# A change to a kernel

A Trainium2 kernel in raw Bass. Each change is traced through the code before it is run; then its result is given, and at the end why.

## The inputs

From the reference program:

~~~python
kernel_name = 'mk_adj_resnorm_d2_adj_r2_fd17ea'
_drawn_inputs = setup_inputs
def setup_inputs(seed: int=0):
    np.random.seed(seed)
    _w = jnp.asarray
    def _rec_inputs():
        import jax
        import jax.numpy as jnp
        _gk = jax.random.key(seed)
        x = -0.000125 + 0.9999 * jax.random.normal(jax.random.fold_in(_gk, 1), (8, 1024, 256), jnp.float32)
        _a = jax.random.bernoulli(jax.random.fold_in(_gk, 2), 0.00390625, (1024, 1024))
        _af = _a.astype(jnp.float32)
        adj = _af
        return (x, adj)
    x, adj = _rec_inputs()
    def _L0_gnn_setup():
        import jax, jax.numpy as jnp
        import numpy as np
        ALPHA = 0.2
        key = jax.random.key(seed)
        k0, k1, k2, k3 = jax.random.split(key, 4)
        B, N, C, F = (64, 512, 256, 256)
        x = jax.random.normal(k0, (B, N, C), dtype=jnp.float32)
        W = jax.random.normal(k1, (C, F), dtype=jnp.float32) * (1.414 / np.sqrt(C + F))
        a = jax.random.normal(k2, (2 * F, 1), dtype=jnp.float32) * (1.414 / np.sqrt(2 * F + 1))
        beta = jnp.ones((1,), dtype=jnp.float32)
        mask = (jax.random.uniform(k3, (N, N)) < 0.3).astype(jnp.float32)
        return {'x': x, 'W': W, 'a': a, 'beta': beta, 'mask': mask}
    _L0_gnn_all = _L0_gnn_setup()
    _L0_gnn_in = {k: v for k, v in _L0_gnn_all.items() if k in ('W', 'a', 'beta')}
    del _L0_gnn_all
    def _L1_gnn_setup():
        import jax, jax.numpy as jnp
        import numpy as np
        B, N, F_IN, F_OUT = (16, 1024, 256, 256)
        key = jax.random.key(seed)
        k1, k2, k3 = jax.random.split(key, 3)
        x = jax.random.normal(k1, (B, N, F_IN), dtype=jnp.float32)
        adj = jax.random.uniform(k2, (N, N), dtype=jnp.float32)
        bound = np.sqrt(6.0 / F_OUT)
        weight = jax.random.uniform(k3, (F_IN, F_OUT), dtype=jnp.float32, minval=-bound, maxval=bound)
        bias = jnp.zeros((F_OUT,), dtype=jnp.float32)
        return {'x': x, 'adj': adj, 'weight': weight, 'bias': bias}
    _L1_gnn_all = _L1_gnn_setup()
    _L1_gnn_in = {k: v for k, v in _L1_gnn_all.items() if k in ('weight', 'bias')}
    del _L1_gnn_all
    return {'x': x, 'adj': adj, 'L0_gnn_W': _L0_gnn_in['W'], 'L0_gnn_a': _L0_gnn_in['a'], 'L0_gnn_beta': _L0_gnn_in['beta'], 'L1_gnn_weight': _L1_gnn_in['weight'], 'L1_gnn_bias': _L1_gnn_in['bias']}
def setup_inputs(seed=0):
    import zlib
    import numpy as np
    out = dict(_drawn_inputs(seed))
    spreads = {'L1_gnn_bias': (0.0, 0.1)}
    factors = {'L0_gnn_a': 6.23}
    for name, (base, spread) in spreads.items():
        noise = np.random.default_rng([zlib.crc32(name.encode()), seed]).standard_normal(out[name].shape)
        drawn = base * np.exp(spread * noise) if base else spread * noise
        out[name] = jnp.asarray(drawn.astype(out[name].dtype))
    for name, factor in factors.items():
        out[name] = (out[name] * factor).astype(out[name].dtype)
    return out
~~~

## The kernel

This version passes the check below. Parts that the changes do not touch are left out, as marked.

~~~python
from contextlib import ExitStack
import concourse.bass as bass
import concourse.mybir as mybir
F32 = mybir.dt.float32
F32R = mybir.dt.float32r
ALU = mybir.AluOpType
ACT = mybir.ActivationFunctionType
AXX = mybir.AxisListType.X
P = 128
B, N, D = 8, 1024, 256
T = N // P
C = D // P
NT = B * T
PAIRS = T // 2
HALF = T // 2 * P
# ... lines 16 to 23 stand in the diff
        def sb(name, shape, dt=F32):
            return ctx.enter_context(nc.sbuf_tensor(name, shape, dt))
        def pb(name):
# ... lines 27 to 32 stand in the diff
        w0_hi = sb("w0_hi", [P, C, D], F32R)
        w0_lo = sb("w0_lo", [P, C, D], F32R)
        w1_hi = sb("w1_hi", [P, C, D], F32R)
        w1_lo = sb("w1_lo", [P, C, D], F32R)
        ident = sb("ident", [P, P])
        beta_ident = sb("beta_ident", [P, P])
        bias_bc = sb("bias_bc", [P, D])
        beta_bc = sb("beta_bc", [P, 1])
# ... lines 41 to 47 stand in the diff
        rest_any = sb("rest_any", [P, T])
# ... lines 49 to 92 stand in the diff
        bank_mix = pb("bank_mix")
        bank_acc = [pb(f"bank_acc{i}") for i in range(4)]
        x_in = [sem(f"x_in{s}") for s in range(XS // 2)]
        out_done = [sem(f"out_done{s}") for s in range(XS // 2)]
        xT_in = [sem(f"xT_in{q}") for q in range(2)]
        adj_in = [sem(f"adj_in{t}") for t in range(T)]
        adjT_in = [sem(f"adjT_in{k}") for k in range(2)]
# ... lines 100 to 102 left out
        v_done, w0_rounded, w1_rounded, w_split = sem("v_done"), sem("w0_rounded"), sem("w1_rounded"), sem("w_split")
# ... lines 104 to 107 left out
        deg_done, deg_clamped, deg_rooted, dis_ready = (
            sem("deg_done"), sem("deg_clamped"), sem("deg_rooted"), sem("dis_ready"))
        x_rounded, x_split = sem("x_rounded"), sem("x_split")
        h_done, h_rounded, h_split = sem("h_done"), sem("h_rounded"), sem("h_split")
        s_ready, s2row_done, s2b_ready = sem("s_ready"), sem("s2row_done"), sem("s2b_ready")
        z_ready, leaky_done, max_done, negmax_done = (
            sem("z_ready"), sem("leaky_done"), sem("max_done"), sem("negmax_done"))
        exp_done, prob_ready = sem("exp_done"), sem("prob_ready")
        pt_done, pt_rounded, pt_split = sem("pt_done"), sem("pt_rounded"), sem("pt_split")
        att_done, eu_done, em_done, elu_done = sem("att_done"), sem("eu_done"), sem("em_done"), sem("elu_done")
        r_done, stats_done, mv_done, ve_done = sem("r_done"), sem("stats_done"), sem("mv_done"), sem("ve_done")
# ... lines 119 to 126 stand in the diff
        def wait(eng, signal, count):
            if not isinstance(count, int) or count > 0:
                eng.wait_ge(signal, count)
        def live(b, t, shift=0):
            return not isinstance(b, int) or 0 <= T * b + t + shift < NT
        def batch_live(b):
            return not isinstance(b, int) or 0 <= b < B
        def steps(eng, step):
# ... lines 135 to 138 left out
                    for t in range(T):
                        step(b, half, u, t)
# ... lines 141 to 146 stand in the diff
            return (T * u + t + shift) % XS
        def adjT_step(b, t):
            k = T * b + t + 1 if isinstance(b, int) else -1
            return k if 0 <= k < T else None
        def deg_steps(b, t):
            g = T * b + t if isinstance(b, int) else T
# ... lines 153 to 155 left out
        def _(sp):
            def load_xT(b, q):
                m = b * PAIRS + q
                wait(sp, h_done, m - 1)
                sp.dma_start(xT_sb[:, q % 2, :, :], xT[m]).then_inc(xT_in[q % 2], 16)
            def load_x(b, u, q):
                s = slot(u, 2 * q)
                sp.dma_start(x1[:, s:s + 2, :], x[b * PAIRS + q]).then_inc(x_in[s // 2], 16)
            def round_(b, half_before, u):
                for c, q in ((b + 1, 2), (b + 1, 3), (b + 2, 0), (b + 2, 1)):
                    if batch_live(c):
                        load_xT(c, q)
# ... lines 168 to 174 stand in the diff
                    if batch_live(b - 1) and batch_live(b + 1):
                        sp.wait_ge(out_done[s // 2], (half_before + 1) * 16)
                        load_x(b + 1, 1 - u, q)
            load_xT(0, 0)
            sp.dma_start(w0_raw, W0).then_inc(w0_in, 16)
            sp.dma_start(a_bc, a.to_broadcast([P, 2 * D])).then_inc(a_in, 16)
            load_xT(0, 1)
            sp.dma_start(beta_bc[:, :], beta.to_broadcast([P, 1])).then_inc(beta_in, 16)
# ... lines 183 to 207 left out
            with sp.Fori(0, (B - 4) // 2) as i:
# ... lines 209 to 211 left out
                round_(b, (b - 1) // 2, b % 2)
            for s in range(XS // 2):
# ... lines 214 to 246 stand in the diff
                    one = slice(k, k + 1)
                    pool.wait_ge(ve_done, n)
                    pool.tensor_tensor(rstd[:, one], var_eps[:, one], neg_half[:, 0:1], ALU.pow).then_inc(rstd_done, 1)
                    pool.wait_ge(rstd_done, n)
                    pool.tensor_tensor(mean_rstd[:, one], mv[:, k, 0:1], rstd[:, one],
                                       ALU.mult).then_inc(mean_rstd_done, 1)
                    pool.wait_ge(mean_rstd_done, n)
                    pool.tensor_tensor(shift[:, one], mean_rstd[:, one], neg_one[:, 0:1],
# ... lines 255 to 278 stand in the diff
            act.wait_ge(w0_in, 16)
# ... lines 280 to 289 stand in the diff
                    s = slot(u, 2 * q + i)
# ... lines 291 to 296 stand in the diff
                act.wait_ge(s2row_done, b * 2 + i + 1)
                nc.scalar.activation(s2b[:, i * HALF:(i + 1) * HALF], bank_mix[:, :], ACT.Copy).then_inc(s2b_ready, 1)
            for q in range(PAIRS):
                act.wait_ge(h_done, q + 1)
                nc.scalar.activation(h_hi[:, 0, 2 * q:2 * q + 2, :], bank_acc[q][:, :].rearrange(
                    "p (j d) -> p j d", j=2), ACT.Copy).then_inc(h_rounded, 1)
            act.wait_ge(w1_in, 16)
# ... lines 304 to 318 stand in the diff
                    round_h(b + 1, 1 - u, t)
                if batch_live(b + 1) and t == 5:
# ... lines 321 to 337 stand in the diff
                        nc.scalar.activation(pt_hi[:, 4 * i:4 * i + 4, :], bank_pt[i][:, :].rearrange(
                            "p (k q) -> p k q", k=4), ACT.Copy).then_inc(pt_rounded, 1)
                if live(b, t, -1):
                    k, s = (t - 1) % SR, slot(u, t, -1)
                    act.wait_ge(shift_done, n)
                    nc.scalar.activation(x1[:, s, :], x1[:, s, :], ACT.Identity, scale=rstd[:, k:k + 1],
                                         bias=shift[:, k:k + 1]).then_inc(x1_ready, 1)
                if batch_live(b - 1) and t >= 4:
                    normalize_out(b - 1, 1 - u, t - 4)
                if live(b, t, 3):
                    tz = (t + 3) % T
# ... lines 349 to 361 stand in the diff
                    nc.scalar.activation(adjT_raw[k % 2], adjT_lo[:, k, :].bitcast(F32), ACT.Abs,
                                         accum_out=rest_sum[:, k:k + 1]).then_inc(adjT_checked, 1)
            steps(act, step)
        @block.vector
        def _(dve):
            dve.memset(row_max[:, :], 0.0)
            dve.wait_ge(w0_in, 16)
            dve.wait_ge(a_in, 16)
            for c in range(C):
                for j in range(2):
                    last = dve.tensor_tensor_reduce(out=products[:, 2 * c + j, :], in0=w0_raw[:, c, :], in1=a_bc[:, j * D:(j + 1) * D],
                                                    scale=1.0, scalar=0.0, op0=ALU.mult, op1=ALU.add,
                                                    accum_out=v12[:, c, j:j + 1])
            last.then_inc(v_done, 1)
            dve.wait_ge(w0_rounded, 1)
            dve.tensor_tensor(w0_lo[:, :, :], w0_raw, w0_hi[:, :, :].bitcast(F32), ALU.subtract).then_inc(w_split, 1)
# ... lines 378 to 412 stand in the diff
                    k = (t + 2) % ZR
                    dve.wait_ge(z_ready, n + 3)
                    dve.scalar_tensor_tensor(out=score[:, k, :], in0=score[:, k, :], scalar=SLOPE,
                                             in1=score[:, k, :], op0=ALU.mult, op1=ALU.max).then_inc(leaky_done, 1)
                if live(b, t, -1):
                    k = (t - 1) % SR
                    dve.bn_aggr(mv[:, k, :], stats[:, k, :]).then_inc(mv_done, 1)
                    if live(b, t, 2):
                        dve.wait_ge(leaky_done, n + 3)
                    dve.wait_ge(mv_done, n)
                    dve.tensor_scalar(var_eps[:, k:k + 1], mv[:, k, 1:2], EPS, None, ALU.add).then_inc(ve_done, 1)
                if live(b, t, 1):
                    k, m = (t + 1) % SR, (t + 1) % T
                    dve.wait_ge(exp_done, n + 2)
# ... lines 427 to 434 stand in the diff
                    m = (t + 2) % T
                    if isinstance(b, int) and n + 2 < T:
                        dve.wait_ge(adj_in[m], 16)
                    if not live(b, t, -1):
                        dve.wait_ge(leaky_done, n + 3)
                    dve.tensor_tensor_reduce(out=score[:, k % ZR, :], in0=score[:, k % ZR, :], in1=adj_sb[:, m, :],
                                             scale=1.0, scalar=-3.4e38, op0=ALU.mult, op1=ALU.max,
# ... lines 442 to 448 stand in the diff
                                    bank_att[:, D:D + 4].rearrange("p (j v) -> p j v", v=2)).then_inc(s_ready, 1)
                if live(b, t, 2):
                    k = (t + 2) % SR
                    dve.wait_ge(max_done, n + 3)
# ... lines 453 to 459 stand in the diff
                if live(b, t, 1):
                    for i in range(2):
                        dve.wait_ge(pt_rounded, n * 2 + 3 + i)
                        dve.tensor_tensor(pt_lo[:, 4 * i:4 * i + 4, :], bank_pt[i][:, :].rearrange(
                            "p (k q) -> p k q", k=4), pt_hi[:, 4 * i:4 * i + 4, :].bitcast(F32),
# ... lines 465 to 473 stand in the diff
                    dve.bn_stats(stats[:, k, :], x1[:, slot(u, t), :]).then_inc(stats_done, 1)
                if out_pair:
                    for i in range(2):
                        dve.bn_aggr(o_mv[:, i, :], o_stats[:, i, :]).then_inc(omv_done, 1)
# ... lines 478 to 484 stand in the diff
                    dve.tensor_copy(adjT_hi[:, k, :], adjT_raw[k % 2]).then_inc(adjT_rounded, 1)
                    dve.wait_ge(adjT_rounded, k + 1)
                    dve.tensor_tensor(adjT_lo[:, k, :], adjT_raw[k % 2], adjT_hi[:, k, :].bitcast(F32),
                                      ALU.subtract).then_inc(adjT_split, 1)
                for m in deg_steps(b, t):
                    dve.wait_ge(adj_in[m], 16)
                    dve.reduce_sum(deg[:, m:m + 1], adj_sb[:, m, :], AXX).then_inc(deg_done, 1)
                i = deg_group(b, t)
                if i is not None:
                    cols = slice(4 * i, 4 * i + 4)
# ... lines 495 to 498 left out
                if i is not None:
                    cols = slice(4 * i, 4 * i + 4)
                    dve.wait_ge(deg_rooted, i + 1)
                    dve.tensor_tensor(dis[:, cols], dis[:, cols], deg_pos[:, cols], ALU.mult).then_inc(dis_ready, 1)
                if isinstance(b, int) and T * b + t == T - 1:
# ... lines 504 to 506 left out
                    dve.reduce_max(rest_max[:, :], bank_mix[0:1, 0:T], AXX).then_inc(rest_max_done, 1)
                    dve.wait_ge(rest_max_done, 1)
                    dve.tensor_scalar(need_rest[:, :], rest_max[:, :], 0.0, None, ALU.is_gt).then_inc(need_rest_ready, 1)
# ... lines 510 to 519 stand in the diff
            dve.wait_ge(beta_in, 16)
            dve.tensor_scalar(beta_ident[:, :], ident[:, :], beta_bc[:, :], None, ALU.mult).then_inc(beta_done, 1)
            steps(dve, step)
        @block.tensor
        def _(pe):
            def product(bank, lhs, rhs, pieces, first=True, last=True, skip=False):
                passes = [(l, r, p) for p in pieces for l, r in ((0, 0), (0, 1), (1, 0))]
                for j, (l, r, p) in enumerate(passes):
# ... lines 528 to 542 stand in the diff
                    at = s_at + 2 * j
                    for c in range(C):
                        pe.matmul(bank_s[:, at:at + 2], xT_sb[:, q % 2, c, cols], v12[:, c, :],
# ... lines 546 to 552 stand in the diff
            def s2_rows(b, par, i):
                if i == 0:
                    pe.wait_ge(s_ready, b * PAIRS + PAIRS)
                for j in range(4):
                    mm = pe.transpose(bank_mix[:, j * P:(j + 1) * P],
                                      s12[:, par, 4 * i + j, 1:2].to_broadcast([P, P]), ident[:, :])
                mm.then_inc(s2row_done, 1)
            def attend(u, i):
                return product(bank_att[:, 0:D], [lambda k, p=p: p[:, k, :] for p in (pt_hi, pt_lo)],
                               [lambda k, h=h: h[:, u, k, 0:D] for h in (h_hi, h_lo)],
# ... lines 563 to 657 stand in the diff
                    loaded.append(pe.value_load(need_rest[0:1, 0:1], min_val=0, max_val=1))
# ... lines 659 to 685 left out
~~~

## The check

Each version is built for the chip and then run in the instruction-level simulator with its race detector on. The run must end, and the outputs must be finite and agree with the reference within bounds. A version can fail by a data race, a semaphore race, a deadlock, NaN or inf, wrong values, a read of memory that it has not written, or a refusal by the build. The simulator fills memory that was never written with NaN and refuses most reads of bytes that still belong to an earlier tile.

## Change 1, to the kernel above

~~~diff
--- before.py
+++ after.py
@@ -16,8 +16,8 @@
 SLOPE = 0.2
 EPS = 1e-5
 TINY = 1.2e-38
-ZR = 4
-SR = 4
+ZR = 2
+SR = 2
 XS = 2 * T
 def build(nc, x, xT, adj, adjT, W0, a, beta, W1, bias, out):
     with ExitStack() as ctx:
@@ -27,6 +27,8 @@
             return ctx.enter_context(nc.psum_tensor(name, [P, 512], F32))
         def sem(name):
             return ctx.enter_context(nc.semaphore(name))
+        def rings(columns):
+            return [columns[:, i, :] for i in range(columns.shape[1])]
         adj_sb = sb("adj_sb", [P, T, N])
         adjT_hi = sb("adjT_hi", [P, T, N], F32R)
         adjT_lo = sb("adjT_lo", [P, T, N], F32R)
@@ -41,7 +43,7 @@
         deg = sb("deg", [P, T])
         deg_pos = sb("deg_pos", [P, T])
         dis = sb("dis", [P, T])
-        neg_half = sb("neg_half", [P, T])
+        neg_half = sb("neg_half", [P, T // 2])
         neg_one = sb("neg_one", [P, 2])
         ones = sb("ones", [P, 1])
         rest_sum = sb("rest_sum", [P, T])
@@ -49,44 +51,34 @@
         rest_max = sb("rest_max", [1, 1])
         need_rest = sb("need_rest", [1, 1], mybir.dt.int32)
         xT_sb = sb("xT_sb", [P, 2, C, 2 * P])
-        xs_hi = sb("xs_hi", [P, 2, C, 2 * P], F32R)
-        xs_lo = sb("xs_lo", [P, 2, C, 2 * P], F32R)
+        xs_hi = sb("xs_hi", [P, C, 2 * P], F32R)
+        xs_lo = sb("xs_lo", [P, C, 2 * P], F32R)
         h_hi = sb("h_hi", [P, 2, T, D], F32R)
         h_lo = sb("h_lo", [P, 2, T, D], F32R)
         s12 = sb("s12", [P, 2, T, 2])
         s2b = sb("s2b", [P, N])
         score = sb("score", [P, ZR, N])
-        row_max = sb("row_max", [P, SR])
-        neg_max = sb("neg_max", [P, SR])
-        row_sum = sb("row_sum", [P, SR])
-        inv_sum = sb("inv_sum", [P, SR])
+        prob = sb("prob", [P, N])
         pt_hi = sb("pt_hi", [P, T, P], F32R)
         pt_lo = sb("pt_lo", [P, T, P], F32R)
-        whole = sb("whole", [P, D])
-        whole_h = sb("whole_h", [P, 2, D])
-        elu = sb("elu", [P, 2, D])
+        elu = sb("elu", [P, D])
+        (row_max, neg_max, row_sum, inv_sum, var_eps, rstd, mean_rstd, shift) = rings(
+            sb("per_row", [P, 8, SR]))
+        o_var_eps, o_rstd, o_mean_rstd, o_shift = rings(sb("o_per_row", [P, 4, 2]))
         stats = sb("stats", [P, SR, 6])
         mv = sb("mv", [P, SR, 2])
-        var_eps = sb("var_eps", [P, SR])
-        rstd = sb("rstd", [P, SR])
-        mean_rstd = sb("mean_rstd", [P, SR])
-        shift = sb("shift", [P, SR])
         x1 = sb("x1", [P, XS, D])
-        x1t_hi = sb("x1t_hi", [P, C * P], F32R)
-        x1t_lo = sb("x1t_lo", [P, C * P], F32R)
-        sup_hi = sb("sup_hi", [P, 2, D], F32R)
-        sup_lo = sb("sup_lo", [P, 2, D], F32R)
+        x1s_hi = sb("x1s_hi", [P, 2, D], F32R)
+        x1s_lo = sb("x1s_lo", [P, 2, D], F32R)
+        gt_hi = sb("gt_hi", [P, 2, C, HALF], F32R)
+        gt_lo = sb("gt_lo", [P, 2, C, HALF], F32R)
         o_stats = sb("o_stats", [P, 2, 6])
         o_mv = sb("o_mv", [P, 2, 2])
-        o_var_eps = sb("o_var_eps", [P, 2])
-        o_rstd = sb("o_rstd", [P, 2])
-        o_mean_rstd = sb("o_mean_rstd", [P, 2])
-        o_shift = sb("o_shift", [P, 2])
         v12 = sb("v12", [P, C, 2])
-        w0_raw = score[:, 3, 0:C * D].rearrange("p (c d) -> p c d", c=C)
-        a_bc = score[:, 3, C * D:C * D + 2 * D]
-        w1_raw = score[:, 2, 0:C * D].rearrange("p (c d) -> p c d", c=C)
-        products = score[:, 1, :].rearrange("p (v d) -> p v d", v=2 * C)
+        w0_raw = s2b[:, 0:C * D].rearrange("p (c d) -> p c d", c=C)
+        a_bc = s2b[:, C * D:C * D + 2 * D]
+        w1_raw = score[:, 1, 0:C * D].rearrange("p (c d) -> p c d", c=C)
+        products = prob[:, :].rearrange("p (v d) -> p v d", v=2 * C)
         adjT_raw = [x1[:, T + 4 * k:T + 4 * k + 4, :].rearrange("p s d -> p (s d)") for k in range(2)]
         bank_pt = [pb("bank_pt0"), pb("bank_pt1")]
         bank_att = pb("bank_att")
@@ -119,8 +111,9 @@
         rstd_done, x1_ready, x1b_done = sem("rstd_done"), sem("x1_ready"), sem("x1b_done")
         mean_rstd_done, shift_done = sem("mean_rstd_done"), sem("shift_done")
         omean_rstd_done, oshift_done = sem("omean_rstd_done"), sem("oshift_done")
-        x1t_done, x1t_rounded, x1t_split = sem("x1t_done"), sem("x1t_rounded"), sem("x1t_split")
-        sup_done, sup_rounded, sup_split = sem("sup_done"), sem("sup_rounded"), sem("sup_split")
+        x1s_done = sem("x1s_done")
+        x1s_rounded, x1s_split, x1s_used = sem("x1s_rounded"), sem("x1s_split"), sem("x1s_used")
+        gt_rounded, gt_split, product_done = sem("gt_rounded"), sem("gt_split"), sem("product_done")
         acc_done, r2_done, ostats_done, omv_done, ove_done, orstd_done, result_ready = (
             sem("acc_done"), sem("r2_done"), sem("ostats_done"), sem("omv_done"), sem("ove_done"),
             sem("orstd_done"), sem("result_ready"))
@@ -141,6 +134,8 @@
             for b in (B - 1, B):
                 for t in range(T):
                     step(b, b // 2, b % 2, t)
+        def x0_part(buffer, q):
+            return buffer[:, q // 2, :, q % 2 * 2 * P:(q % 2 + 1) * 2 * P]
         def deg_group(b, t):
             return {-1: 0, 2: 1}.get(T * b + t) if isinstance(b, int) else None
         def slot(u, t, shift=0):
@@ -168,7 +163,7 @@
                 for q in range(PAIRS):
                     s = slot(1 - u, 2 * q)
                     if batch_live(b - 1):
-                        sp.wait_ge(result_ready, (b - 1) * PAIRS + q + 1)
+                        sp.wait_ge(result_ready, (b - 1) * PAIRS + q + 2)
                         sp.dma_start(out[(b - 1) * PAIRS + q], x1[:, s:s + 2, :]).then_inc(out_done[s // 2], 16)
                 for q in range(PAIRS):
                     s = slot(1 - u, 2 * q)
@@ -214,33 +209,45 @@
                 sp.wait_ge(out_done[s], 16 * (B // 2))
         @block.gpsimd
         def _(pool):
-            pool.memset(neg_half[:, :], -0.5)
-            pool.memset(neg_one[:, :], -1.0)
+            pool.memset(neg_half[:, :], -0.5).then_inc(omean_rstd_done, 1)
+            pool.memset(neg_one[:, :], -1.0).then_inc(result_ready, 1)
             pool.memset(ones[:, :], 1.0)
             pool.memset(ident[:, :], 0.0).then_inc(const_done, 1)
             pool.wait_ge(const_done, 1)
             pool.affine_select(out=ident[:, :], in_=ident[:, :], compare_op=ALU.not_equal, fill=1.0, base=0,
                                pattern=[[-1, P]], channel_multiplier=1).then_inc(const_done, 1)
             pool.wait_ge(const_done, 2)
-            def rest_of_h(b, par, q):
-                pool.wait_ge(h_rounded, b * PAIRS + q + 1)
-                pool.tensor_tensor(h_lo[:, par, 2 * q:2 * q + 2, :], whole_h[:, :, :],
-                                   h_hi[:, par, 2 * q:2 * q + 2, :].bitcast(F32), ALU.subtract).then_inc(h_split, 1)
+            def rest_of_x(b, q):
+                pool.wait_ge(x_rounded, b * PAIRS + q + 1)
+                pool.tensor_tensor(xs_lo[:, :, :], xT_sb[:, q % 2, :, :], xs_hi[:, :, :].bitcast(F32),
+                                   ALU.subtract).then_inc(x_split, 1)
             def step(b, half, u, t):
                 n = b * T + t
+                if batch_live(b + 1) and t == 0:
+                    rest_of_x(b + 1, 0)
                 if live(b, t, -2):
-                    pool.wait_ge(x1t_rounded, n - 1)
-                    pool.tensor_tensor(x1t_lo[:, :], whole[:, :], x1t_hi[:, :].bitcast(F32),
-                                       ALU.subtract).then_inc(x1t_split, 1)
+                    k, s = (t - 2) % T, slot(u, t, -2)
+                    wait(pool, x1s_used, n - 3)
+                    if isinstance(b, int) and n in (2, 6):
+                        pool.wait_ge(dis_ready, n // 4 + 1)
+                    pool.wait_ge(x1_ready, n - 1)
+                    if live(b, t, -1):
+                        pool.wait_ge(r_done, n)
+                    pool.tensor_tensor(elu[:, :], x1[:, s, :], dis[:, k:k + 1].to_broadcast([P, D]),
+                                       ALU.mult).then_inc(x1s_done, 1)
+                    pool.wait_ge(x1s_rounded, n - 1)
+                    pool.wait_ge(x1s_done, n - 1)
+                    pool.tensor_tensor(x1s_lo[:, t % 2, :], elu[:, :], x1s_hi[:, t % 2, :].bitcast(F32),
+                                       ALU.subtract).then_inc(x1s_split, 1)
                 if batch_live(b - 1) and t >= 4:
                     m = (b - 1) * PAIRS + t - 3
-                    wait(pool, result_ready, m - 1)
+                    pool.wait_ge(result_ready, m)
                     pool.wait_ge(ove_done, m)
                     pool.tensor_tensor(o_rstd[:, :], o_var_eps[:, :], neg_half[:, 0:2], ALU.pow).then_inc(orstd_done, 1)
                     pool.wait_ge(orstd_done, m)
                     pool.tensor_tensor(o_mean_rstd[:, :], o_mv[:, :, 0], o_rstd[:, :],
                                        ALU.mult).then_inc(omean_rstd_done, 1)
-                    pool.wait_ge(omean_rstd_done, m)
+                    pool.wait_ge(omean_rstd_done, m + 1)
                     pool.tensor_tensor(o_shift[:, :], o_mean_rstd[:, :], neg_one[:, :], ALU.mult).then_inc(oshift_done, 1)
                 if live(b, t, -1):
                     k = (t - 1) % SR
@@ -255,24 +262,22 @@
                                        ALU.mult).then_inc(shift_done, 1)
                 if live(b, t, -2):
                     s = slot(u, t, -2)
-                    pool.wait_ge(sup_rounded, n - 1)
-                    pool.tensor_tensor(sup_lo[:, t % 2, :], whole[:, :], sup_hi[:, t % 2, :].bitcast(F32),
-                                       ALU.subtract).then_inc(sup_split, 1)
                     if isinstance(b, int) and n == 2:
                         pool.wait_ge(bias_in, 16)
+                    pool.wait_ge(x1s_split, n - 1)
                     pool.tensor_tensor(x1[:, s, :], x1[:, s, :], bias_bc[:, :], ALU.add).then_inc(x1b_done, 1)
                 if live(b, t):
                     s = slot(u, t)
                     pool.wait_ge(x_in[s // 2], (half + 1) * 16)
                     pool.wait_ge(elu_done, n + 1)
-                    pool.tensor_tensor(x1[:, s, :], x1[:, s, :], elu[:, t % 2, :], ALU.add).then_inc(r_done, 1)
-                if batch_live(b + 1) and t < 4:
-                    rest_of_h(b + 1, 1 - u, t)
+                    pool.tensor_tensor(x1[:, s, :], x1[:, s, :], elu[:, :], ALU.add).then_inc(r_done, 1)
+                if batch_live(b + 1) and t < 3:
+                    rest_of_x(b + 1, t + 1)
                 i = deg_group(b, t)
                 if i is not None:
                     cols = slice(4 * i, 4 * i + 4)
                     pool.wait_ge(deg_clamped, i + 1)
-                    pool.tensor_tensor(dis[:, cols], deg[:, cols], neg_half[:, cols], ALU.pow).then_inc(deg_rooted, 1)
+                    pool.tensor_tensor(dis[:, cols], deg[:, cols], neg_half[:, :], ALU.pow).then_inc(deg_rooted, 1)
             steps(pool, step)
         @block.scalar
         def _(act):
@@ -280,10 +285,8 @@
             nc.scalar.activation(w0_hi[:, :, :], w0_raw, ACT.Copy).then_inc(w0_rounded, 1)
             def round_h(b, par, q):
                 act.wait_ge(h_done, b * PAIRS + q + 1)
-                pair = bank_mix[:, :].rearrange("p (j d) -> p j d", j=2)
-                nc.scalar.activation(h_hi[:, par, 2 * q:2 * q + 2, :], pair, ACT.Copy)
-                wait(act, h_split, b * PAIRS + q)
-                nc.scalar.activation(whole_h[:, :, :], pair, ACT.Copy).then_inc(h_rounded, 1)
+                nc.scalar.activation(h_hi[:, par, 2 * q:2 * q + 2, :], bank_mix[:, :].rearrange(
+                    "p (j d) -> p j d", j=2), ACT.Copy).then_inc(h_rounded, 1)
             def normalize_out(b, u, q):
                 act.wait_ge(oshift_done, b * PAIRS + q + 1)
                 for i in range(2):
@@ -291,6 +294,13 @@
                     last = nc.scalar.activation(x1[:, s, :], x1[:, s, :], ACT.Identity,
                                                 scale=o_rstd[:, i:i + 1], bias=o_shift[:, i:i + 1])
                 last.then_inc(result_ready, 1)
+            def round_gt(b, i):
+                if i == 0:
+                    act.wait_ge(acc_done, b + 1)
+                else:
+                    act.wait_ge(x1s_used, b * T + T)
+                for c in range(C):
+                    nc.scalar.activation(gt_hi[:, i, c, :], bank_acc[2 * i + c][:, :], ACT.Copy).then_inc(gt_rounded, 1)
             def copy_s2(b, i):
                 if i == 0:
                     wait(act, z_ready, b * T)
@@ -304,15 +314,23 @@
             nc.scalar.activation(w1_hi[:, :, :], w1_raw, ACT.Copy).then_inc(w1_rounded, 1)
             def step(b, half, u, t):
                 n = b * T + t
+                if batch_live(b + 1) and t == 5:
+                    copy_s2(b + 1, 0)
                 if live(b, t, -2):
-                    act.wait_ge(x1t_done, n - 1)
-                    nc.scalar.activation(x1t_hi[:, :], bank_mix[:, 0:D], ACT.Copy)
-                    wait(act, sup_split, n - 2)
-                    nc.scalar.activation(whole[:, :], bank_mix[:, 0:D], ACT.Copy).then_inc(x1t_rounded, 1)
+                    k, s = (t - 2) % T, slot(u, t, -2)
+                    if isinstance(b, int) and n in (2, 6):
+                        act.wait_ge(dis_ready, n // 4 + 1)
+                    wait(act, x1s_used, n - 3)
+                    act.wait_ge(x1_ready, n - 1)
+                    nc.scalar.activation(x1s_hi[:, t % 2, :], x1[:, s, :], ACT.Copy,
+                                         scale=dis[:, k:k + 1]).then_inc(x1s_rounded, 1)
+                if batch_live(b - 1) and t == 2:
+                    round_gt(b - 1, 0)
                 if live(b, t, 1):
                     k = (t + 1) % SR
+                    wait(act, pt_done, n * 2 + 2)
                     act.wait_ge(negmax_done, n + 2)
-                    nc.scalar.activation(score[:, k % ZR, :], score[:, k % ZR, :], ACT.Exp,
+                    nc.scalar.activation(prob[:, :], score[:, k % ZR, :], ACT.Exp,
                                          bias=neg_max[:, k:k + 1],
                                          accum_out=row_sum[:, k:k + 1]).then_inc(exp_done, 1)
                 if batch_live(b + 1) and t < 4:
@@ -321,17 +339,13 @@
                     copy_s2(b + 1, 1)
                 if live(b, t):
                     act.wait_ge(att_done, n + 1)
-                    wait(act, r_done, n - 1)
-                    nc.scalar.activation(elu[:, t % 2, :], bank_att[:, 0:D], ACT.Exp,
+                    wait(act, r_done, n)
+                    if live(b, t, -2):
+                        act.wait_ge(x1s_split, n - 1)
+                    nc.scalar.activation(elu[:, :], bank_att[:, 0:D], ACT.Exp,
                                          scale=inv_sum[:, t % SR:t % SR + 1]).then_inc(eu_done, 1)
-                if live(b, t, -2):
-                    k = (t - 2) % T
-                    act.wait_ge(sup_done, n - 1)
-                    if isinstance(b, int) and n in (2, 6):
-                        act.wait_ge(dis_ready, n // 4 + 1)
-                    nc.scalar.activation(sup_hi[:, t % 2, :], bank_mix[:, 0:D], ACT.Copy, scale=dis[:, k:k + 1])
-                    nc.scalar.activation(whole[:, :], bank_mix[:, 0:D], ACT.Copy,
-                                         scale=dis[:, k:k + 1]).then_inc(sup_rounded, 1)
+                if batch_live(b - 1) and t == 2:
+                    round_gt(b - 1, 1)
                 if live(b, t, 1):
                     for i in range(2):
                         act.wait_ge(pt_done, n * 2 + 3 + i)
@@ -349,13 +363,11 @@
                     par = u if t + 3 < T else 1 - u
                     if tz == 0:
                         act.wait_ge(s2b_ready, b * 2 + 4)
-                    if isinstance(b, int) and n in (-1, 0):
+                    if isinstance(b, int) and n == -2:
                         act.wait_ge(w_split, 2)
-                    wait(act, pt_done, n * 2)
+                    wait(act, exp_done, n + 2)
                     nc.scalar.activation(score[:, (t + 3) % ZR, :], s2b[:, :], ACT.Identity,
                                          bias=s12[:, par, tz, 0:1]).then_inc(z_ready, 1)
-                if batch_live(b + 1) and t == 4:
-                    copy_s2(b + 1, 0)
                 k = adjT_step(b, t)
                 if k is not None:
                     act.wait_ge(adjT_split, k + 1)
@@ -378,35 +390,40 @@
             def split_x(b, q):
                 m = b * PAIRS + q
                 dve.wait_ge(xT_in[q % 2], (b * 2 + q // 2 + 1) * 16)
-                wait(dve, h_done, m - 1)
-                dve.tensor_copy(xs_hi[:, q % 2, :, :], xT_sb[:, q % 2, :, :]).then_inc(x_rounded, 1)
-                dve.wait_ge(x_rounded, m + 1)
-                dve.tensor_tensor(xs_lo[:, q % 2, :, :], xT_sb[:, q % 2, :, :],
-                                  xs_hi[:, q % 2, :, :].bitcast(F32), ALU.subtract).then_inc(x_split, 1)
-            def rest_of_h0(q):
-                dve.wait_ge(h_rounded, q + 1)
-                dve.tensor_tensor(h_lo[:, 0, 2 * q:2 * q + 2, :], bank_acc[q][:, :].rearrange("p (j d) -> p j d", j=2),
-                                  h_hi[:, 0, 2 * q:2 * q + 2, :].bitcast(F32), ALU.subtract).then_inc(h_split, 1)
-            def residual(b, u, i):
-                dve.wait_ge(x1b_done, b * T + T)
-                dve.wait_ge(acc_done, b * 2 + i + 1)
-                for j in range(4 * i, 4 * i + 4):
-                    s = slot(u, j)
-                    dve.scalar_tensor_tensor(out=x1[:, s, :], in0=bank_acc[j // 2][:, (j % 2) * D:(j % 2 + 1) * D],
-                                             scalar=dis[:, j:j + 1], in1=x1[:, s, :], op0=ALU.mult,
+                if isinstance(b, int) and b == 0:
+                    dve.tensor_copy(x0_part(gt_hi, q), xT_sb[:, q % 2, :, :]).then_inc(x_rounded, 1)
+                    dve.wait_ge(x_rounded, m + 1)
+                    dve.tensor_tensor(x0_part(gt_lo, q), xT_sb[:, q % 2, :, :],
+                                      x0_part(gt_hi, q).bitcast(F32), ALU.subtract).then_inc(x_split, 1)
+                else:
+                    dve.wait_ge(h_done, m)
+                    dve.tensor_copy(xs_hi[:, :, :], xT_sb[:, q % 2, :, :]).then_inc(x_rounded, 1)
+            def rest_of_h(b, par, q, bank):
+                dve.wait_ge(h_rounded, b * PAIRS + q + 1)
+                dve.tensor_tensor(h_lo[:, par, 2 * q:2 * q + 2, :], bank[:, :].rearrange("p (j d) -> p j d", j=2),
+                                  h_hi[:, par, 2 * q:2 * q + 2, :].bitcast(F32), ALU.subtract).then_inc(h_split, 1)
+            def rest_of_gt(b, i):
+                for c in range(C):
+                    dve.wait_ge(gt_rounded, b * 4 + 2 * i + c + 1)
+                    dve.tensor_tensor(gt_lo[:, i, c, :], bank_acc[2 * i + c][:, :], gt_hi[:, i, c, :].bitcast(F32),
+                                      ALU.subtract).then_inc(gt_split, 1)
+            def residual(b, u, q):
+                if q == 0:
+                    dve.wait_ge(x1b_done, b * T + T)
+                dve.wait_ge(product_done, b * PAIRS + q + 1)
+                for j in range(2):
+                    m = 2 * q + j
+                    s = slot(u, m)
+                    dve.scalar_tensor_tensor(out=x1[:, s, :], in0=bank_mix[:, j * D:(j + 1) * D],
+                                             scalar=dis[:, m:m + 1], in1=x1[:, s, :], op0=ALU.mult,
                                              op1=ALU.add).then_inc(r2_done, 1)
             def step(b, half, u, t):
                 n = b * T + t
                 out_pair = batch_live(b - 1) and 3 <= t < 7
                 if batch_live(b + 1) and t == 0:
                     split_x(b + 1, 0)
-                if out_pair:
-                    for i in range(2):
-                        s = slot(1 - u, 2 * (t - 3) + i)
-                        dve.wait_ge(r2_done, b * T - T + 2 * (t - 3) + i + 1)
-                        dve.bn_stats(o_stats[:, i, :], x1[:, s, :]).then_inc(ostats_done, 1)
-                if batch_live(b - 1) and t == 3:
-                    residual(b - 1, 1 - u, 1)
+                if batch_live(b - 1) and t == 2:
+                    rest_of_gt(b - 1, 0)
                 if live(b, t, -1):
                     dve.wait_ge(stats_done, n)
                 if live(b, t, 2):
@@ -427,8 +444,8 @@
                     dve.reciprocal(inv_sum[:, k:k + 1], row_sum[:, k:k + 1])
                     if isinstance(b, int) and n == -1:
                         dve.wait_ge(beta_done, 1)
-                    dve.scalar_tensor_tensor(out=score[:, k % ZR, m * P:(m + 1) * P], in0=beta_ident[:, :],
-                                             scalar=row_sum[:, k:k + 1], in1=score[:, k % ZR, m * P:(m + 1) * P],
+                    dve.scalar_tensor_tensor(out=prob[:, m * P:(m + 1) * P], in0=beta_ident[:, :],
+                                             scalar=row_sum[:, k:k + 1], in1=prob[:, m * P:(m + 1) * P],
                                              op0=ALU.mult, op1=ALU.add).then_inc(prob_ready, 1)
                 if live(b, t, 2):
                     k = (t + 2) % SR
@@ -442,7 +459,7 @@
                                              accum_out=row_max[:, k:k + 1]).then_inc(max_done, 1)
                 if live(b, t):
                     dve.wait_ge(eu_done, n + 1)
-                    dve.tensor_scalar(elu[:, t % 2, :], elu[:, t % 2, :], 1.0, -1.0,
+                    dve.tensor_scalar(elu[:, :], elu[:, :], 1.0, -1.0,
                                       ALU.min, ALU.add).then_inc(em_done, 1)
                 if batch_live(b + 1) and live(b, t) and t < 4:
                     dve.tensor_copy(s12[:, 1 - u, 2 * t:2 * t + 2, :],
@@ -453,7 +470,7 @@
                     dve.tensor_scalar(neg_max[:, k:k + 1], row_max[:, k:k + 1], -1.0, None,
                                       ALU.mult).then_inc(negmax_done, 1)
                 if live(b, t):
-                    e = elu[:, t % 2, :]
+                    e = elu[:, :]
                     dve.wait_ge(em_done, n + 1)
                     dve.scalar_tensor_tensor(out=e, in0=bank_att[:, 0:D], scalar=inv_sum[:, t % SR:t % SR + 1],
                                              in1=e, op0=ALU.mult, op1=ALU.max).then_inc(elu_done, 1)
@@ -465,9 +482,17 @@
                             ALU.subtract).then_inc(pt_split, 1)
                 if batch_live(b + 1) and t < 3:
                     split_x(b + 1, t + 1)
+                if batch_live(b + 1) and t < 4:
+                    rest_of_h(b + 1, 1 - u, t, bank_mix)
                 if out_pair:
-                    wait(dve, omean_rstd_done, b * PAIRS - PAIRS + t - 3)
-                    dve.wait_ge(ostats_done, b * T - T + 2 * (t - 3) + 2)
+                    q = t - 3
+                    residual(b - 1, 1 - u, q)
+                    for i in range(2):
+                        s = slot(1 - u, 2 * q + i)
+                        dve.wait_ge(r2_done, b * T - T + 2 * q + i + 1)
+                        dve.bn_stats(o_stats[:, i, :], x1[:, s, :]).then_inc(ostats_done, 1)
+                    dve.wait_ge(omean_rstd_done, b * PAIRS - PAIRS + q + 1)
+                    dve.wait_ge(ostats_done, b * T - T + 2 * q + 2)
                 if live(b, t):
                     k = t % SR
                     dve.wait_ge(r_done, n + 1)
@@ -478,7 +503,7 @@
                     dve.wait_ge(omv_done, b * T - T + 2 * (t - 3) + 2)
                     dve.tensor_scalar(o_var_eps[:, :], o_mv[:, :, 1], EPS, None, ALU.add).then_inc(ove_done, 1)
                 if batch_live(b - 1) and t == 2:
-                    residual(b - 1, 1 - u, 0)
+                    rest_of_gt(b - 1, 1)
                 k = adjT_step(b, t)
                 if k is not None:
                     dve.wait_ge(adjT_in[k % 2], 16 * (k // 2 + 1))
@@ -510,10 +535,10 @@
             for q in range(PAIRS):
                 split_x(0, q)
                 if q:
-                    rest_of_h0(q - 1)
+                    rest_of_h(0, 0, q - 1, bank_acc[q - 1])
             dve.wait_ge(h_done, PAIRS)
             dve.tensor_copy(s12[:, 0, :, :], bank_mix[:, 0:2 * T].rearrange("p (j v) -> p j v", v=2)).then_inc(s_ready, PAIRS)
-            rest_of_h0(PAIRS - 1)
+            rest_of_h(0, 0, PAIRS - 1, bank_acc[PAIRS - 1])
             dve.wait_ge(w1_rounded, 1)
             dve.tensor_tensor(w1_lo[:, :, :], w1_raw, w1_hi[:, :, :].bitcast(F32), ALU.subtract).then_inc(w_split, 1)
             dve.wait_ge(const_done, 2)
@@ -528,15 +553,7 @@
                     mm = pe.matmul(bank, lhs[l](p), rhs[r](p), start=first and j == 0,
                                    stop=last and j == len(passes) - 1, skip_group_check=skip)
                 return mm
-            def mix_taken_before(b, u, t):
-                n = b * T + t
-                if batch_live(b + 1) and t == 5:
-                    pe.wait_ge(s2b_ready, b * 2 + 3)
-                elif live(b, t, -3):
-                    pe.wait_ge(sup_rounded, n - 2)
-                elif batch_live(b + 1) and 1 <= t < 4:
-                    pe.wait_ge(h_rounded, b * PAIRS + PAIRS + t)
-            def make_h(b, q, bank, bank_s, s_at, s_first):
+            def make_h(b, q, parts, bank, bank_s, s_at, s_first):
                 pe.wait_ge(x_split, b * PAIRS + q + 1)
                 for j in range(2):
                     cols = slice(j * P, (j + 1) * P)
@@ -546,7 +563,7 @@
                                   start=s_first and c == 0, stop=c == C - 1, skip_group_check=not s_first)
                 for j in range(2):
                     cols = slice(j * P, (j + 1) * P)
-                    x_parts = [lambda c, s=s: s[:, q % 2, c, cols] for s in (xs_hi, xs_lo)]
+                    x_parts = [lambda c, s=s: s[:, c, cols] for s in parts]
                     mm = product(bank[:, j * D:(j + 1) * D], x_parts,
                                  [lambda c, w=w: w[:, c, :] for w in (w0_hi, w0_lo)], range(C))
                 mm.then_inc(h_done, 1)
@@ -563,95 +580,94 @@
                                range(4 * i, 4 * i + 4), first=i == 0, last=i == 1)
             def accumulate(par, k, i, need_rest_value):
                 def one_pass(l, r, first=False, last=False):
-                    for j in range(4 * i, 4 * i + 4):
-                        mm = pe.matmul(bank_acc[j // 2][:, (j % 2) * D:(j % 2 + 1) * D],
-                                       l[:, k, j * P:(j + 1) * P], r[:, par, :],
-                                       start=first and k == 0 and j % 2 == 0, stop=last and k == T - 1,
-                                       skip_group_check=True)
+                    for c in range(C):
+                        mm = pe.matmul(bank_acc[2 * i + c][:, :], l[:, par, c * P:(c + 1) * P],
+                                       r[:, k, i * HALF:(i + 1) * HALF], start=first and k == 0,
+                                       stop=last and k == T - 1)
                     return mm
-                one_pass(adjT_hi, sup_hi, first=True)
+                one_pass(x1s_hi, adjT_hi, first=True)
                 if need_rest_value is None:
-                    one_pass(adjT_lo, sup_hi)
+                    one_pass(x1s_hi, adjT_lo)
                 else:
                     with pe.If(need_rest_value != 0):
-                        one_pass(adjT_lo, sup_hi)
-                mm = one_pass(adjT_hi, sup_lo, last=True)
-                if k == T - 1:
-                    mm.then_inc(acc_done, 1)
+                        one_pass(x1s_hi, adjT_lo)
+                mm = one_pass(x1s_lo, adjT_hi, last=True)
+                return mm
+            def times_w1(q):
+                for j in range(2):
+                    cols = slice((q % 2 * 2 + j) * P, (q % 2 * 2 + j + 1) * P)
+                    mm = product(bank_mix[:, j * D:(j + 1) * D],
+                                 [lambda c, g=g: g[:, q // 2, c, cols] for g in (gt_hi, gt_lo)],
+                                 [lambda c, w=w: w[:, c, :] for w in (w1_hi, w1_lo)], range(C))
+                mm.then_inc(product_done, 1)
             pe.wait_ge(v_done, 1)
             pe.wait_ge(w_split, 1)
             for q in range(PAIRS):
-                make_h(0, q, bank_acc[q], bank_mix, 4 * q, True)
+                make_h(0, q, [x0_part(g, q) for g in (gt_hi, gt_lo)], bank_acc[q], bank_mix, 4 * q, True)
             pe.wait_ge(const_done, 2)
             loaded = []
             def rest_flag(b):
                 return None if isinstance(b, int) and b < 1 else loaded[0]
             def step(b, half, u, t):
                 n = b * T + t
-                if live(b, t, -2):
-                    mix_taken_before(b, u, t)
-                    pe.wait_ge(x1_ready, n - 1)
-                    s = slot(u, t, -2)
-                    for c in range(C):
-                        mm = pe.transpose(bank_mix[:, c * P:(c + 1) * P], x1[:, s, c * P:(c + 1) * P], ident[:, :])
-                    mm.then_inc(x1t_done, 1)
+                if live(b, t, -3):
+                    k = (t - 3) % T
+                    if k == 0:
+                        wait(pe, gt_split, b * 4)
+                    accumulate((t - 1) % 2, k, 1, rest_flag(b)).then_inc(x1s_used, 1)
+                if batch_live(b + 1) and t == 5:
+                    if isinstance(b, int) and b == 0:
+                        pe.wait_ge(h_split, 2 * PAIRS)
+                    wait(pe, r2_done, b * T - T + 4)
+                    s2_rows(b + 1, 1 - u, 0)
                 if live(b, t):
                     if t == 0:
                         pe.wait_ge(h_split, b * PAIRS + PAIRS)
                     wait(pe, elu_done, n)
                     pe.wait_ge(pt_split, n * 2 + 1)
                     attend(u, 0)
-                if batch_live(b + 1) and t in (0, 1, 2, 3, 5):
-                    if live(b, t, -2):
-                        pe.wait_ge(x1t_rounded, n - 1)
-                    else:
-                        mix_taken_before(b, u, t)
-                    if t < 4:
-                        make_h(b + 1, t, bank_mix, bank_att, D, False)
-                    else:
-                        s2_rows(b + 1, 1 - u, 1)
+                if batch_live(b + 1) and t < 4:
+                    if t > 0:
+                        pe.wait_ge(h_split, b * PAIRS + PAIRS + t)
+                    make_h(b + 1, t, [xs_hi, xs_lo], bank_mix, bank_att, D, False)
+                if batch_live(b + 1) and t == 5:
+                    pe.wait_ge(s2b_ready, b * 2 + 3)
+                    s2_rows(b + 1, 1 - u, 1)
                 if live(b, t):
                     pe.wait_ge(pt_split, n * 2 + 2)
                     attend(u, 1).then_inc(att_done, 1)
-                if batch_live(b + 1) and t in (0, 1, 2, 3, 5):
-                    if t < 4:
-                        pe.wait_ge(h_rounded, b * PAIRS + PAIRS + t + 1)
-                    else:
+                if batch_live(b - 1) and 3 <= t < 7:
+                    q = t - 3
+                    if batch_live(b + 1) and t == 3:
+                        pe.wait_ge(h_split, b * PAIRS + 2 * PAIRS)
+                    elif batch_live(b + 1) and t == 5:
                         pe.wait_ge(s2b_ready, b * 2 + 4)
-                if live(b, t, -2):
-                    if isinstance(b, int) and n == 2:
-                        pe.wait_ge(w_split, 2)
-                    pe.wait_ge(x1t_split, n - 1)
-                    product(bank_mix[:, 0:D],
-                            [lambda c, s=s: s[:, c * P:(c + 1) * P] for s in (x1t_hi, x1t_lo)],
-                            [lambda c, w=w: w[:, c, :] for w in (w1_hi, w1_lo)], range(C)).then_inc(sup_done, 1)
+                    elif t > 3:
+                        pe.wait_ge(r2_done, b * T - T + 2 * q)
+                    if q % 2 == 0:
+                        pe.wait_ge(gt_split, b * 4 - 2 + q)
+                    times_w1(q)
                 if live(b, t, 1):
                     pe.wait_ge(prob_ready, n + 2)
                     for i in range(2):
                         for j in range(4):
                             k = 4 * i + j
-                            mm = pe.transpose(bank_pt[i][:, j * P:(j + 1) * P],
-                                              score[:, (t + 1) % ZR, k * P:(k + 1) * P], ident[:, :])
+                            mm = pe.transpose(bank_pt[i][:, j * P:(j + 1) * P], prob[:, k * P:(k + 1) * P],
+                                              ident[:, :])
                         mm.then_inc(pt_done, 1)
-                k = (t - 3) % T
-                if live(b, t, -3):
-                    if isinstance(b, int) and n - 3 < T:
+                if live(b, t, -2):
+                    k = (t - 2) % T
+                    if isinstance(b, int) and n - 2 < T:
                         pe.wait_ge(adjT_split, k + 1)
                     if k == 0:
-                        wait(pe, r2_done, b * T - T + 4)
-                    pe.wait_ge(sup_split, n - 2)
-                    accumulate((t - 1) % 2, k, 0, rest_flag(b))
-                if batch_live(b + 1) and t == 4:
-                    if live(b, t, -2):
-                        pe.wait_ge(sup_rounded, n - 1)
-                    s2_rows(b + 1, 1 - u, 0)
-                if live(b, t, -3):
-                    if k == 0:
-                        wait(pe, r2_done, b * T - T + 8)
-                    accumulate((t - 1) % 2, k, 1, rest_flag(b))
+                        wait(pe, gt_split, b * 4 - 2)
+                    pe.wait_ge(x1s_split, n - 1)
+                    mm = accumulate(t % 2, k, 0, rest_flag(b))
+                    if k == T - 1:
+                        mm.then_inc(acc_done, 1)
                 if isinstance(b, int) and n == T - 1:
                     pe.wait_ge(rest_any_done, 1)
-                    pe.wait_ge(sup_rounded, n - 1)
+                    pe.wait_ge(s2b_ready, 4)
                     pe.matmul(bank_mix[0:1, 0:T], ones[:, :], rest_any[:, :], start=True,
                               stop=True).then_inc(rest_count_done, 1)
                     pe.wait_ge(need_rest_ready, 1)
~~~

### Trace

1. Hunks in order.
 - `ZR`, `SR` go from 4 to 2. `rings` yields column views. `neg_half` becomes [P,4].
 - `xs_hi/lo` lose their ring. `prob` [P,N] is new. `elu` is one buffer. Per-row scalars are packed. `x1s_*` and `gt_*` replace `x1t_*` and `sup_*`. The `w0_raw`, `a_bc`, `w1_raw`, `products` aliases move.
 - Semaphores `x1s_*`, `gt_*`, `product_done` are new; `x0_part` is a view of gt.
 - SP waits `result_ready` one higher.
 - Pool: memsets increment `omean_rstd_done` and `result_ready`; `rest_of_x`, x1s scaling and low part.
 - ACT: direct `round_h`, `round_gt`, `copy_s2` part 0 at t == 5, exp into `prob`, new waits on z.
 - DVE: `split_x`, `rest_of_h`, `rest_of_gt`, and `residual` per pair from `bank_mix`.
 - PE: `accumulate` forms the transposed product in `bank_acc`, `times_w1` writes `bank_mix`, and waits on that bank are rearranged.

2. Do two slots suffice for score? z of tile n+3 waits `exp_done, n + 2`, the exp of tile n+1, which read the same slot. DVE updates of that tile precede its exp through `negmax_done`. Closed.

3. Per-row slots: `row_sum` of tile n+1 overwrites tile n-1. ACT first waits `pt_done, n * 2 + 2`, which follows `prob_ready` n+1 and so the DVE reads for tile n-1. `neg_max` of n+2 follows DVE's wait for `exp_done, n + 2`. Pool's `shift` for n-1 overwrites n-3; pool has waited `x1_ready, n - 1`, above the n-2 needed. `var_eps` for n-1 follows `r_done` n, incremented after pool's pow for n-3. Ordered.

4. Is `prob` protected? Exp of tile n+1 waits for both transposes of tile n. Its prologue alias `products` was only written inside DVE, up to the instruction that raises `v_done`, and the first exp is behind `negmax_done`.

5. Aliases: `w0_raw` and `a_bc` sit in `s2b`. The first write is `copy_s2(0, 0)`, behind `s2row_done`, which is behind PE's `v_done` and `w_split` 1. `w1_raw` is in slot 1, first written by z of tile 1 at n = -2, with `act.wait_ge(w_split, 2)`. The SP line loading W1 and the prologue range of `steps` are left out.

6. Shifted counts: `result_ready` has 1 from the pool memset. Pair index 0 of the output needs 2, and SP asks `(b - 1) * PAIRS + q + 2`, which is 2 at b=1, q=0. Pool asks m=1 first, met by the memset; ACT cannot increment before pool's `oshift_done`. `omean_rstd_done` asks m+1. Consistent.

7. `elu` is shared scratch: pool writes x1*dis after `r_done, n`; ACT's exp for tile n waits `x1s_split, n - 1` and `r_done, n`. The bias add on the same x1 slot follows `x1s_rounded` and `x1s_split`. Safe.

8. `x1s` parity: tile n-2 goes into slot t%2, which tile n-4 held. `x1s_used, n - 3` counts tiles 0 to n-4. PE uses parity t%2 for tile n-2 and (t-1)%2 for tile n-3. Matches.

9. `accumulate`: lhs [P,128], rhs [P,512], one 2 KiB bank each; start only at k = 0 on the first pass. The two halves use banks 0,1 and 2,3. At k = 0 the waits are `gt_split` 4b-2 and 4b, both from DVE at t = 2. Then G^T columns times W1 give [nodes, D], with dis on both sides. The algebra holds.

10. `gt` progress at b=1: PE at t=1 raises `acc_done` to 1; ACT at t=2 rounds half 0; PE's start of t=2 raises `x1s_used` to 8, releasing half 1. DVE's two `rest_of_gt` calls both run at t=2. PE's half 0 with k=0 at t=2 needs `gt_split` 2 only. Progress holds here.

11. `bank_mix` hand-over at t=3: is the wait before `times_w1(0)` reachable? At b=1, t=3, n=11, both `batch_live(0)` and `batch_live(2)` hold. PE order: `make_h(2, 3, ...)`, `attend(u, 1)`, then `pe.wait_ge(h_split, b * PAIRS + 2 * PAIRS)`, value 12, then `times_w1(0)`, and only afterwards the transposes of tile n+1 = 12.

12. Who brings `h_split` to 12? Each `rest_of_h` adds 1: four for batch 0, four for batch 1 (during b=0), four for batch 2 (during b=1, t=0..3). The twelfth is `rest_of_h(2, 0, 3, bank_mix)` in DVE's step t=3.

13. What stands ahead of it on DVE? In the same step, the `live(b, t, 1)` block does `dve.wait_ge(pt_rounded, n * 2 + 3 + i)`, values 25 and 26. It is printed before `split_x` and before `rest_of_h`. Tile m supplies counts 2m+1 and 2m+2, so 25 is tile 12's first half.

14. `pt_rounded` 25 comes from ACT after `act.wait_ge(pt_done, n * 2 + 3 + i)`, again 25. `pt_done` 25 comes from PE's transposes of tile 12 at step n=11, since step n=10 covered tile 11. They lie behind PE's wait for `h_split` 12. The ring is: PE waits `h_split` 12, DVE waits `pt_rounded` 25, ACT waits `pt_done` 25, PE transposes come later. Each engine's stream stops at an unmet wait, so no schedule escapes.

15. Why not at b=0? `batch_live(-1)` is false, so `times_w1` and its wait do not exist; on `h_split`, `make_h(1, t)` for t>0 waits only for the previous DVE step's part. At t=5 the comparable wait `s2b_ready, b * 2 + 4` is met by ACT's `copy_s2(b + 1, 1)`, placed before ACT's waits for tile n+1's transposes. At t=4, `r2_done` comes from DVE's step 3. Only t=3 closes a ring.

16. Ranking: the printed order gives a certain four-link ring at b=1, t=3, before any batch's output is stored. No race or uninitialised read was found on the steps ahead of it. The forecast is a deadlock.

Verdict before the run: it deadlocks (chance of passing: 3 in 100).

### Result

The version deadlocked.

~~~text
DeadlockException: Deadlock detected!
simulate(): machine quiescent with 7 timeline(s) still parked — deadlock:
  Core 0: PE waits for DVE, DVE waits for ACT, ACT waits for PE.
  The program has branches, so an instruction said to be still to come may never run.
  Core 0: PE is stuck at I-4517 (EventSemaphore, just before kernel.py:553): h_split (Sem154) is 11 and must be >= 12. DVE I-2586 (TensorTensor, kernel.py:403) adds 1 on each pass of its loop, and DVE is stuck in that loop at I-2714; 7 more instructions would add to it.
  Core 0: DVE is stuck at I-2714 (TensorTensor, kernel.py:480): pt_rounded (Sem165) is 24 and must be >= 25. ACT I-1442 (Activation, kernel.py:352) adds 1 on each pass of its loop, and ACT is stuck in that loop at I-1550; 45 more instructions would add to it.
  Core 0: ACT is stuck at I-1550 (Activation, kernel.py:352): pt_done (Sem164) is 24 and must be >= 25. PE I-4251 (Matmult, kernel.py:655) adds 1 on each pass of its loop, and PE is stuck in that loop at I-4517; 45 more instructions would add to it.
  Core 0: SP is stuck at I-6207 (FusedRegOps, just before kernel.py:167): result_ready (Sem195) is 1 and must be >= 2. ACT I-1591 (Activation, kernel.py:294) would add 1, but comes 19 instructions after I-1550, where ACT is stuck; 15 more instructions would add to it.
  Core 0: PL is stuck at I-630 (EventSemaphore, just before kernel.py:236): x1_ready (Sem176) is 10 and must be >= 11. ACT I-1448 (Activation, kernel.py:357) adds 1 on each pass of its loop, and ACT is stuck in that loop at I-1550; 24 more instructions would add to it.
~~~

## Trying a fix

Steps 11 to 14 of the trace found this ring: PE at `h_split` 11 of 12, DVE at `pt_rounded` 24 of 25, ACT at `pt_done` 24 of 25. DVE has to supply `rest_of_h` before its `pt_rounded` wait, which keeps the `bank_mix` hand-over guarded.

~~~diff
--- before.py
+++ after.py
@@ -475,4 +475,6 @@
                     dve.scalar_tensor_tensor(out=e, in0=bank_att[:, 0:D], scalar=inv_sum[:, t % SR:t % SR + 1],
                                              in1=e, op0=ALU.mult, op1=ALU.max).then_inc(elu_done, 1)
+                if batch_live(b + 1) and t < 4:
+                    rest_of_h(b + 1, 1 - u, t, bank_mix)
                 if live(b, t, 1):
                     for i in range(2):
@@ -483,6 +485,4 @@
                 if batch_live(b + 1) and t < 3:
                     split_x(b + 1, t + 1)
-                if batch_live(b + 1) and t < 4:
-                    rest_of_h(b + 1, 1 - u, t, bank_mix)
                 if out_pair:
                     q = t - 3
~~~

At its new place `rest_of_h` needs only `h_rounded`, which ACT raises after `make_h` and before its `pt_done` waits, so `h_split` 12 no longer depends on the transposes of tile 12. No count, buffer or wait value changes. The later `bank_mix` hand-overs at t = 4, 5 and 6 rest on `r2_done` and `s2b_ready` from places already passed. The risk is a race or second ring in batches that the deadlock kept from running. Chance of passing: 86 in 100.

The patched version passed the check.

The run confirms that the ring is gone and that no race or second ring shows in any batch; the patched version was not run on a chip. The patch cures the fault. DVE's `pt_lo` work and `split_x` now come after `rest_of_h` in the step; they already came after `h_rounded`, since ACT raises it ahead of `pt_rounded` for tile n+1. Placing `times_w1(0)` after PE's transposes is another place, untested. "Before its `pt_done` waits" is too wide: `wait(act, pt_done, n * 2 + 2)` precedes `round_h`, already met by tile n's transposes. "From places already passed" holds for `r2_done`, which comes from DVE's previous step; `s2b_ready` at t = 5 comes from ACT in the same step, ahead of its waits for tile n+1's transposes.

## Why change 1 failed

The deciding rule comes from the code: each engine's stream stops at an unmet wait. Before the change PE waited in this place for `h_rounded`, which ACT raised ahead of its waits for tile n+1's transposes, and `whole_h` let Pool form the low part without `bank_mix`. A chip would hang too (not run): the Trainium skill's page on debugging hangs lists an unsatisfiable set of semaphore waits as a usual cause of kernel hangs.

The trace in hindsight. The forecast of a deadlock was right, and for the real cause. Steps 11 to 14 decided it, and they hold. Step 5 names left-out lines, the SP load of W1 and the prologue range, and rests no verdict on them. The result settles that b=0 passes and the stop falls at b=1. The later pairs of step 15 did not run in the failing version. The patched version keeps the same waits there and ends, which supports that only t=3 closed a ring.

To carry over. When a change makes one engine wait for another engine's work, such as the evacuation of a shared PSUM bank, list what that other engine waits for ahead of that work in its stream. Check that none of it comes from work the first engine issues after its own wait.
